# A change to a kernel

A Trainium2 kernel in raw Bass. Each change is traced through the code before it is run; then its result is given, and at the end why.

## The inputs

From the reference program:

~~~python
kernel_name = 'mk_xattn_ffn_d4_seqx_r8_94c0ba'
~~~

The reference program's inputs, by name, type and shape:

~~~text
x: float32 [32, 64, 128]
ctx_1024: float32 [32, 64, 128]
L0_xattn_ln1_g: float32 [128]
L0_xattn_ln1_b: float32 [128]
L0_xattn_ln2_g: float32 [128]
L0_xattn_ln2_b: float32 [128]
L0_xattn_Wq: float32 [128, 1024]
L0_xattn_Wkv: float32 [128, 2048]
L0_xattn_Wo: float32 [1024, 128]
L0_ffn_ln_gamma: float32 [128]
L0_ffn_ln_beta: float32 [128]
L0_ffn_fc1_q: int32 [128, 512]
L0_ffn_fc1_scales: float32 [1, 512]
L0_ffn_fc1_bias: float32 [512]
L0_ffn_fc2_q: int32 [512, 128]
L0_ffn_fc2_scales: float32 [4, 128]
L0_ffn_fc2_bias: float32 [128]
L1_xattn_Wq: float32 [128, 128]
L1_xattn_bq: float32 [128]
L1_xattn_Wk: float32 [128, 128]
L1_xattn_bk: float32 [128]
L1_xattn_Wv: float32 [128, 128]
L1_xattn_bv: float32 [128]
L1_xattn_Wo: float32 [128, 128]
L1_xattn_bo: float32 [128]
L1_ffn_w_r1: float32 [128, 32]
L1_ffn_b_r1: float32 [32]
L1_ffn_w_r2: float32 [32, 8]
L1_ffn_b_r2: float32 [8]
L1_ffn_w_h1: float32 [128, 32]
L1_ffn_b_h1: float32 [32]
L1_ffn_w_h2: float32 [32, 1]
L1_ffn_b_h2: float32 [1]
L1_ffn_expert_w1: float32 [8, 256, 64]
L1_ffn_expert_b1: float32 [8, 64]
L1_ffn_expert_w2: float32 [8, 64, 384]
L1_ffn_expert_b2: float32 [8, 384]
L1_ffn_w_s1: float32 [256, 64]
L1_ffn_b_s1: float32 [64]
L1_ffn_w_s2: float32 [64, 384]
L1_ffn_b_s2: float32 [384]
L1_ffn_shared_weight: float32 []
L1_ffn_w_f1: float32 [128, 256]
L1_ffn_b_f1: float32 [256]
L1_ffn_w_f2: float32 [256, 128]
L1_ffn_b_f2: float32 [128]
L1_ffn_integration_weight: float32 [128]
L1_ffn_mu: float32 [128]
L2_xattn_Wq: float32 [128, 128]
L2_xattn_bq: float32 [128]
L2_xattn_Wk: float32 [128, 128]
L2_xattn_bk: float32 [128]
L2_xattn_Wv: float32 [128, 128]
L2_xattn_bv: float32 [128]
L2_xattn_Wo: float32 [128, 128]
L2_xattn_bo: float32 [128]
L2_ffn_W_in: float32 [128, 512]
L2_ffn_b_in: float32 [512]
L2_ffn_W_out: float32 [512, 128]
L2_ffn_b_out: float32 [128]
L3_xattn_Wq: float32 [128, 128]
L3_xattn_bq: float32 [128]
L3_xattn_Wk: float32 [128, 128]
L3_xattn_bk: float32 [128]
L3_xattn_Wv: float32 [128, 128]
L3_xattn_bv: float32 [128]
L3_xattn_Wo: float32 [128, 128]
L3_xattn_bo: float32 [128]
L3_ffn_gate_w: float32 [8, 128]
L3_ffn_weight: float32 [8, 128, 128]
~~~

## The kernel

This version passes the check below. Parts that the changes do not touch are left out, as marked.

~~~python
from contextlib import ExitStack
import numpy as np
import concourse.bass as bass
from concourse import mybir
F32 = mybir.dt.float32
BF16 = mybir.dt.bfloat16
I32 = mybir.dt.int32
U32 = mybir.dt.uint32
ALU = mybir.AluOpType
ACT = mybir.ActivationFunctionType
AX = mybir.AxisListType
B, S, D = 32, 64, 128
# ... lines 13 to 17 left out
H0, DH0 = 16, 64
# ... lines 19 to 21 left out
F0 = 512
FC = F0 // P
E, HE = 8, 64
EC = E * HE // P
# ... lines 26 to 67 left out
    def before(self, job, t, more=0):
# ... lines 69 to 93 left out
ROWS, NROWS = pack([("f0_b2", D), ("a1_bo", D), ("a2_bo", D), ("a3_bo", D), ("f2_bo", D),
                    ("f0_s1", F0), ("f0_s2", FC * D), ("b_r2", E)])
W0, NW0 = pack([("q", 1024), ("k", 1024), ("v", 1024), ("o", 1024)])
WA, NWA = pack([(f"{a}{w}", D) for a in ("a1", "a2", "a3") for w in "qkvo"])
W1F, NW1F = pack([("e1x", 512), ("e1v", 512), ("e2", EC * 384), ("s1x", HE), ("s1v", HE), ("s2", 384),
                  ("r1", 32), ("r2", E), ("h1", 32), ("h2", P), ("f1", 256), ("f2", 256)])
W2F, NW2F = pack([("in", F0), ("out", F0)])
W3F, NW3F = pack([("gate", E), ("w", E * D)])
CONST, NCONST = pack([("ident", P), ("two", HE), ("head", H2), ("half", 2), ("iota", E), ("m1", P),
                      ("m2", S), ("m3", S), ("sel", EC * P), ("selw", 2 * P)])
def build(nc, A, out, stop=99):
    banks = Banks()
    ctx = ExitStack()
    with ctx:
# ... lines 108 to 126 left out
        w0q = sb("w0q", [P, 2, F0], I32)
# ... lines 128 to 145 left out
        sclA = sb("sclA", [P, H0, D])
        prjB = sb("prjB", [P, H0, D])
        f0w1 = sb("f0w1", [P, F0])
# ... lines 149 to 201 left out
        def sp_load_be2(sp):
            sp.wait_ge(zeroed, 1)
            for q in range(3):
                sp.dma_start(be2[32 * q:32 * q + E, :], A["b_e2"]).then_inc(loaded_be2, 16)
# ... lines 206 to 344 left out
        class Tail:
# ... lines 346 to 400 left out
            def turn(self, pe, t):
                norm, base = (normB, self.base2) if self.double else (normA, self.base)
                k = self.plan.bank("lnt", t)
                fill(pe, self.plan, "lnt", t)
                pe.wait_ge(norm.y_ready, t.times(1, base + 1))
                nc.tensor.transpose(ps(k, P), yln[:, t.n % 2, norm.i, :], ident).then_inc(full[k], 1)
# ... lines 407 to 432 left out
        q0T = carve(2 * H0 * P).rearrange("p (u b h q) -> p u b h q", u=2, b=2, h=H0)
# ... lines 434 to 436 left out
        u0T = carve(2 * H0 * P).rearrange("p (u h q) -> p u h q", u=2, h=H0)
# ... lines 438 to 443 left out
        def a0_pe(pe, step):
# ... lines 445 to 460 left out
            if t.valid(TILES):
# ... lines 462 to 465 left out
                for h in range(H0):
                    m = nc.tensor.matmul(ps(a0.bank("out", t), D), u0T[:, u, h, :], prjB[:, h, :], start=h == 0, stop=h == H0 - 1)
# ... lines 468 to 491 left out
            if t.valid(TILES):
                tail_a0.turn(pe, t)
# ... lines 494 to 555 left out
        def a0_dve(dve, step):
            t = step - 3
            if t.valid(TILES):
                for b in range(2):
                    filled(dve, a0, f"s{b}a", t)
                    filled(dve, a0, f"s{b}b", t)
                    nc.vector.tensor_reduce(negmax0[:, b, :], psum[:, 2 * b:2 * b + 2, :].rearrange("p a (g k) -> p (a g) k", g=4),
                                            AX.X, ALU.max, negate=True).then_inc(a0_max, 1)
# ... lines 564 to 647 left out
        def f0_pe(pe, step):
# ... lines 649 to 669 left out
            if t.valid(TILES):
                tail_f0.turn(pe, t)
# ... lines 672 to 708 left out
        def a1_pe(pe, step):
# ... lines 710 to 743 left out
            t = step - 4
            if t.valid(TILES):
                tail_a1.turn(pe, t)
            t = step - 1
            if t.valid(TILES):
                u, k = t.n % 2, a1.bank("pt", t)
                fill(pe, a1, "pt", t)
                pe.wait_ge(a1_probs, t.times(1, 1))
                nc.tensor.transpose(ps(k, P), p1[:, u, :], ident).then_inc(full[k], 1)
        def a1_act(act, step):
            t = step - 1
            if t.valid(TILES):
                u, k = t.n % 2, a1.bank("s", t)
                act.wait_ge(a1_max, t.times(1, 1))
                nc.scalar.activation(e1[:, u, :], ps(k, P), ACT.Exp, bias=sm1[:, u, 0:1], accum_out=sm1[:, u, 1:2]) \
                    .then_inc(free[k], 1)
            t = step
            if t.valid(TILES):
                u, k = t.n % 2, a1.bank("qk", t)
                if t.n == 0:
                    act.wait_ge(bqs_ready, 3)
                filled(act, a1, "qk", t)
                nc.scalar.activation(qk1[:, u, 0, :], ps(k, P), ACT.Identity, bias=bqs[:, 0:1], scale=D ** -0.5)
                nc.scalar.activation(qk1[:, u, 1, :], ps(k, P, P), ACT.Identity, bias=vec("a1_bk")).then_inc(free[k], 1)
            t = step - 4
            if t.valid(TILES):
                tail_a1.store(act, t)
            t = step - 1
            if t.valid(TILES):
                u, k = t.n % 2, a1.bank("pt", t)
                filled(act, a1, "pt", t)
                nc.scalar.activation(pT1[:, u, :], ps(k, P), ACT.Copy).then_inc(free[k], 1)
        def a1_dve(dve, step):
            t = step - 1
            if t.valid(TILES):
                u, k = t.n % 2, a1.bank("s", t)
                filled(dve, a1, "s", t)
                nc.vector.tensor_reduce(sm1[:, u, 0:1], ps(k, P), AX.X, ALU.max, negate=True).then_inc(a1_max, 1)
            t = step - 2
            if t.valid(TILES):
                u, k = t.n % 2, a1.bank("att", t)
                filled(dve, a1, "att", t)
                nc.vector.scalar_tensor_tensor(out=y1[:, u, :], in0=ps(k, P), scalar=vec("a1_bv"), in1=cols(lnT, t),
                                               op0=ALU.add, op1=ALU.add).then_inc(free[k], 1)
            t = step
            if t.valid(TILES):
                u, k = t.n % 2, a1.bank("v", t)
                filled(dve, a1, "v", t)
                nc.vector.tensor_copy(v1[:, u, :], ps(k, P)).then_inc(free[k], 1)
            t = step - 1
            if t.valid(TILES):
                u = t.n % 2
                stored(dve, a1, "s", t)
                nc.vector.reciprocal(sm1[:, u, 2:3], sm1[:, u, 1:2]).then_inc(a1_rsum, 1)
                dve.wait_ge(a1_rsum, t.times(1, 1))
                nc.vector.tensor_scalar(p1[:, u, :], e1[:, u, :], sm1[:, u, 2:3], None, ALU.mult).then_inc(a1_probs, 1)
            t = step - 3
            if t.valid(TILES):
                tail_a1.add(dve, t)
                tail_a1.apply(dve, t)
        def a1_pool(pool, step):
            t = step
            if t.valid(TILES):
                if t.n == 0:
                    have(pool, "cT")
                if t.n >= 2:
                    filled(pool, a1, "v", t - 2)
                pool.tensor_copy(ctile[:, t.n % 2, :], cols(cT, t)).then_inc(a1_ctile, 1)
            t = step - 3
            if t.valid(TILES):
                tail_a1.root(pool, t)
        pe_parts.append(lambda e: run_steps(e, TILES, 4, lambda s: a1_pe(e, s)))
        act_parts.append(lambda e: e.preload_act_table(ACT.Exp))
        act_parts.append(lambda e: run_steps(e, TILES, 4, lambda s: a1_act(e, s)))
        dve_parts.append(lambda e: run_steps(e, TILES, 4, lambda s: a1_dve(e, s)))
        pool_parts.append(lambda e: run_steps(e, TILES, 4, lambda s: a1_pool(e, s)))
        PAIRS = B * S // C1 // 2
        TC = C1 // P
        SRC = ("s", 0, 1)
        ITER = range(2)
# ... lines 824 to 839 stand in the diff
            return [(s, p) for s in SRC for p in parts(int(x[-1])) if (p == BETA) == (x[1] == "a")]
        JOBS = {"R": ["r1"], "L": ["lg"], "O": ["oh", "wt"], "W": ["cw0", "cw1"], "Z": ["xo"]}
        for it in ITER:
            JOBS[f"H{it}"] = [f"h{it}{c}" for c in range(EC)] + [f"hs{it}"]
            JOBS[f"M{it}"] = [f"m{it}{k}{c}" for k in range(2) for c in range(EC)]
            for x in (f"Ca{it}", f"Cb{it}"):
# ... lines 846 to 852 stand in the diff
        f1_X = carve(2 * C1).rearrange("p (n t) -> p n t", n=2)
        f1_V = carve(2 * C1).rearrange("p (n t) -> p n t", n=2)
        f1_H = carve(2 * EC * C1).rearrange("p (n c t) -> p n c t", n=2, c=EC)
        f1_Hm = carve(2 * 2 * EC * C1).rearrange("p (n k c t) -> p n k c t", n=2, k=2, c=EC)
        f1_bb = carve(2 * 3 * C1).rearrange("p (n s t) -> p n s t", n=2, s=3)
        f1_Hs = w0[:, 0:2 * C1].rearrange("p (n t) -> p n t", n=2)
        f1_cw = w0[:, 2 * C1:8 * C1].rearrange("p (n s t) -> p n s t", n=2, s=3)
        f1_tg = f1_H[:, :, 0:3, :]
        f1_ta = [sclA[:, 0:12, :].rearrange("p h d -> p (h d)").rearrange("p (s t) -> p s t", s=3),
                 prjB[:, 0:12, :].rearrange("p h d -> p (h d)").rearrange("p (s t) -> p s t", s=3)]
        f1_N = [sclA[:, 12:16, :].rearrange("p h d -> p (h d)"),
                prjB[:, 12:16, :].rearrange("p h d -> p (h d)")]
        f1_lb = sb("f1_lb", [P, 2, 3, C1])
        f1_lg = sb("f1_lg", [P, 2, TC, E])
        f1_m8 = sb("f1_m8", [P, 2, TC, 8])
        f1_ix = sb("f1_ix", [P, 2, TC, 8], U32)
        f1_ixf = sb("f1_ixf", [P, 2, TC, 2])
        f1_d = sb("f1_d", [P, 2, TC])
        f1_th = sb("f1_th", [P, 2, TC])
        f1_w = sb("f1_w", [P, 2, TC, 2])
        f1_ohT, f1_oh = over(ctx_tok, [2 * C1, 2 * TC * 96])
        f1_ohT = f1_ohT[0:96, :].bitcast(BF16).rearrange("p (n s t) -> p n s t", n=2, s=2)
        f1_oh = f1_oh.bitcast(BF16).rearrange("p (n i s e) -> p n i s e", n=2, i=TC, s=2)
        f1_wT = w0q[0:2, :, :].bitcast(F32)
        def s1(name):
            return [sem(f"f1_{name}{n}") for n in range(2)]
        f1_xin, f1_gap, f1_tanh, f1_weights, f1_onehot = (s1(x) for x in ("xin", "gap", "tanh", "weights", "onehot"))
        f1_clamped, f1_exped, f1_log, f1_err, f1_beta, f1_betaerr = (
            s1(x) for x in ("clamped", "exped", "log", "err", "beta", "betaerr"))
        f1_v, f1_xnext, f1_x = (s1(x) for x in ("v", "xnext", "x"))
        f1_chain = sem("f1_chain")
        CHAIN = 32
        def f1n(t, per, k):
            k += t.n // 2 * per
            return k if t.pair is None else t.pair * per + k
        def tiles_ready(eng, tail, t):
            eng.wait_ge(free[tail.plan.banks["lnt"][0]], t.times(TC, tail.plan.at["lnt", 0] + TC + 1))
        def w1(name, a=0, b=None, rows_=P):
            s0, n = W1F[name]
            return w1f[0:rows_, s0 + a:s0 + (n if b is None else b)]
        def f1_pe(pe, x, t):
            n = t.n % 2
            it = int(x[-1]) if x[-1].isdigit() else 0
            def start(job):
                fill(pe, f1, job, t)
                return f1.bank(job, t)
            if x == "R":
                k = start("r1")
                pe.wait_ge(f1_xin[n], f1n(t, 1, 1))
                nc.tensor.matmul(psum[0:32, k, :], w1("r1"), f1_X[:, n, :], start=True, stop=True).then_inc(full[k], 1)
            if x == "L":
                k = start("lg")
                stored(pe, f1, "r1", t)
                for i in range(TC):
                    m = nc.tensor.matmul(ps(k, E, E * i), f1_bb[0:32, n, 1, i * P:(i + 1) * P], w1("r2", rows_=32), start=True, stop=True)
                m.then_inc(full[k], 1)
            if x == "O":
                k = start("oh")
                pe.wait_ge(f1_onehot[n], f1n(t, 2, 2))
                bank = psum[0:96, k, :].bitcast(BF16)
                for s in range(2):
                    for i in range(TC):
                        m = nc.tensor.transpose(bank[:, (s * TC + i) * P:(s * TC + i + 1) * P], f1_oh[:, n, i, s, :], identb[:, :])
                m.then_inc(full[k], 1)
                k = start("wt")
                pe.wait_ge(f1_weights[n], f1n(t, 2, 2))
                for i in range(TC):
                    m = nc.tensor.transpose(psum[0:2, k, i * P:(i + 1) * P], f1_w[:, n, i, :], ident)
                m.then_inc(full[k], 1)
            if x == "W":
                stored(pe, f1, "wt", t)
                for s in range(2):
                    k = start(f"cw{s}")
                    nc.tensor.matmul(ps(k), mat(const, CONST, "selw")[0:2, s * P:(s + 1) * P], f1_wT[:, n, :], start=True, stop=True) \
                        .then_inc(full[k], 1)
            if x[0] == "H":
                if it == 0:
                    pe.wait_ge(f1_xin[n], f1n(t, 1, 1))
                else:
                    pe.wait_ge(f1_x[n], f1n(t, 2, 1))
                    pe.wait_ge(f1_v[n], f1n(t, 1, 1))
# ... lines 934 to 940 left out
                    m.then_inc(full[k], 1)
            if x[0] == "M":
                if it == 0:
                    stored(pe, f1, "oh", t)
                for s in range(2):
                    for c in range(EC):
                        k = start(f"m{it}{s}{c}")
                        nc.tensor.matmul(ps(k), selb[:, c, :], f1_ohT[:, n, s, :], start=True, stop=True).then_inc(full[k], 1)
            if x[0] == "C":
                for s, p in controls(x):
                    k = start(f"c{it}{s}{p}")
                    if s == "s":
                        stored(pe, f1, f"hs{it}", t)
                        m = nc.tensor.matmul(ps(k), w1("s2", p * D, (p + 1) * D, HE), f1_Hs[0:HE, n, :], start=True, stop=True)
                    else:
                        nc.tensor.matmul(ps(k), be2b[:, p * D:(p + 1) * D], f1_ohT[:, n, s, :], start=True, stop=False)
                        for c in range(EC):
                            if p == BETA:
                                stored(pe, f1, f"m{it}{s}{c}", t)
                            m = nc.tensor.matmul(ps(k), w1("e2", c * 384 + p * D, c * 384 + (p + 1) * D), f1_Hm[:, n, s, c, :],
                                                 start=False, stop=c == EC - 1)
                    m.then_inc(full[k], 1)
            if x[0] == "F":
                pe.wait_ge(f1_xnext[n], f1n(t, 2, it + 1))
                k = start(f"hh{it}")
                nc.tensor.matmul(psum[0:32, k, :], w1("h1"), f1_N[n], start=True, stop=True).then_inc(full[k], 1)
                for j in range(2):
                    k = start(f"f1{it}{j}")
                    nc.tensor.matmul(ps(k), w1("f1", j * P, (j + 1) * P), f1_N[n], start=True, stop=True).then_inc(full[k], 1)
            if x[0] == "G":
                k = start(f"ha{it}")
                stored(pe, f1, f"hh{it}", t)
                nc.tensor.matmul(ps(k), w1("h2", rows_=32), f1_bb[0:32, n, 0, :], start=True, stop=True).then_inc(full[k], 1)
                k = start(f"f2{it}")
                for j in range(2):
                    stored(pe, f1, f"f1{it}{j}", t)
                    m = nc.tensor.matmul(ps(k), w1("f2", j * D, (j + 1) * D), f1_bb[:, n, 1 + j, :], start=j == 0, stop=j == 1)
                m.then_inc(full[k], 1)
            if x == "Z":
                k = start("xo")
                pe.wait_ge(f1_x[n], f1n(t, 2, 2))
                for i in range(TC):
                    m = nc.tensor.transpose(ps(k, P, i * P), f1_X[:, n, i * P:(i + 1) * P], ident)
                m.then_inc(full[k], 1)
        def f1_act(act, x, t):
            n = t.n % 2
            it = int(x[-1]) if x[-1].isdigit() else 0
            def take(job):
                filled(act, f1, job, t)
                return f1.bank(job, t)
            if x == "R":
                k = take("r1")
                nc.scalar.activation(f1_bb[0:32, n, 1, :], psum[0:32, k, :], ACT.Gelu, bias=vec("b_r1")[0:32, :]).then_inc(free[k], 1)
            if x == "L":
                act.wait_ge(f1_gap[n], f1n(t, 1, 1))
                nc.scalar.activation(f1_th[:, n, :], f1_d[:, n, :], ACT.Tanh, scale=0.5).then_inc(f1_tanh[n], 1)
            if x == "O":
                k = take("oh")
                nc.scalar.activation(f1_ohT[:, n, :, :].rearrange("p s t -> p (s t)"), psum[0:96, k, :].bitcast(BF16), ACT.Copy) \
                    .then_inc(free[k], 1)
                k = take("wt")
                nc.scalar.activation(f1_wT[:, n, :], psum[0:2, k, :], ACT.Copy).then_inc(free[k], 1)
            if x == "W":
                for s in range(2):
                    k = take(f"cw{s}")
                    nc.scalar.activation(f1_cw[:, n, 1 + s, :], ps(k), ACT.Identity, scale=dv("omsw")).then_inc(free[k], 1)
            if x[0] == "H":
                for c in range(EC):
                    k = take(f"h{it}{c}")
                    nc.scalar.activation(f1_H[:, n, c, :], ps(k), ACT.Gelu, bias=vec("b_e1", c)).then_inc(free[k], 1)
                k = take(f"hs{it}")
                nc.scalar.activation(f1_Hs[0:HE, n, :], psum[0:HE, k, :], ACT.Gelu, bias=vec("b_s1")[0:HE, :]).then_inc(free[k], 1)
            if x[0] == "C":
                for s, p in controls(x):
                    i = SRC.index(s)
                    k = take(f"c{it}{s}{p}")
                    if p == BETA:
                        m = nc.scalar.activation(f1_bb[:, n, i, :], ps(k), ACT.Identity, bias=vec("b_s2", BETA) if s == "s" else 0.0)
                    else:
                        o = f1_tg[:, n, i, :] if p == GATE else f1_ta[n][:, i, :]
# ... lines 1021 to 1027 stand in the diff
                act.wait_ge(f1_exped[n], f1n(t, 2, it + 1))
                nc.scalar.activation(f1_lb[:, n, :, :], f1_lb[:, n, :, :], ACT.Ln, bias=1.0).then_inc(f1_log[n], 1)
                act.preload_act_table(ACT.Gelu)
            if x[0] == "F":
                k = take(f"hh{it}")
                nc.scalar.activation(f1_bb[0:32, n, 0, :], psum[0:32, k, :], ACT.Gelu, bias=vec("b_h1")[0:32, :]).then_inc(free[k], 1)
                for j in range(2):
                    k = take(f"f1{it}{j}")
# ... lines 1036 to 1041 stand in the diff
            it = int(x[-1]) if x[-1].isdigit() else 0
            def link(m):
                chain[0] += 1
                m.then_inc(f1_chain, 1)
                dve.wait_ge(f1_chain, chain[0] if t.pair is None else t.pair * CHAIN + chain[0])
            if x == "L":
                k = f1.bank("lg", t)
                filled(dve, f1, "lg", t)
                b_r2 = mat(rows, ROWS, "b_r2").unsqueeze(1).to_broadcast((P, TC, E))
                nc.vector.tensor_tensor(f1_lg[:, n, :, :], ps(k, TC * E).rearrange("p (i e) -> p i e", i=TC), b_r2, ALU.add) \
                    .then_inc(free[k], 1)
                stored(dve, f1, "lg", t)
                carry(dve, "dve")
                for i in range(TC):
                    m = nc.vector.max(f1_m8[:, n, i, :], f1_lg[:, n, i, :])
                link(m)
                nc.vector.tensor_tensor(f1_d[:, n, :], f1_m8[:, n, :, 1], f1_m8[:, n, :, 0], ALU.subtract).then_inc(f1_gap[n], 1)
                for i in range(TC):
                    m = nc.vector.max_index(f1_ix[:, n, i, :], f1_m8[:, n, i, :], f1_lg[:, n, i, :])
                link(m)
                link(nc.vector.tensor_copy(f1_ixf[:, n, :, :], f1_ix[:, n, :, 0:2]))
                iota = mat(const, CONST, "iota").unsqueeze(1).unsqueeze(1).to_broadcast((P, TC, 3, E))
                for s in range(2):
                    o = f1_oh[:, n, :, s, :].rearrange("p i (r e) -> p i r e", r=3)[:, :, :, 0:E]
                    ix = f1_ixf[:, n, :, s:s + 1].unsqueeze(3).to_broadcast((P, TC, 3, E))
                    nc.vector.tensor_tensor(o, iota, ix, ALU.is_equal).then_inc(f1_onehot[n], 1)
                dve.wait_ge(f1_tanh[n], f1n(t, 1, 1))
                for s, sign in ((0, -0.5), (1, 0.5)):
                    nc.vector.tensor_scalar(f1_w[:, n, :, s], f1_th[:, n, :], sign, 0.5, ALU.mult, ALU.add).then_inc(f1_weights[n], 1)
            if x[0] == "M":
                for s in range(2):
                    for c in range(EC):
                        k = f1.bank(f"m{it}{s}{c}", t)
                        if s == 0:
                            stored(dve, f1, f"h{it}{c}", t)
                        filled(dve, f1, f"m{it}{s}{c}", t)
                        nc.vector.tensor_tensor(f1_Hm[:, n, s, c, :], f1_H[:, n, c, :], ps(k), ALU.mult).then_inc(free[k], 1)
            if x[:2] == "Ca":
                if it == 0:
                    dve.wait_ge(f1_xin[n], f1n(t, 1, 1))
                else:
                    dve.wait_ge(f1_x[n], f1n(t, 2, 1))
                nc.vector.tensor_scalar(f1_N[n], f1_X[:, n, :], -1.0, vec("mu"), ALU.mult, ALU.add).then_inc(f1_err[n], 1)
# ... lines 1085 to 1091 stand in the diff
                if it:
                    v = f1_V[:, n, :].unsqueeze(1).to_broadcast((P, 3, C1))
                    link(nc.vector.scalar_tensor_tensor(out=f1_ta[n], in0=f1_ta[n], scalar=1.0, in1=v, op0=ALU.add, op1=ALU.mult))
                dve.wait_ge(f1_log[n], f1n(t, 2, it + 1))
                nc.vector.tensor_tensor(f1_lb[:, n, :, :], f1_bb[:, n, :, :], f1_lb[:, n, :, :], ALU.max).then_inc(f1_beta[n], 1)
                dve.wait_ge(f1_betaerr[n], f1n(t, 2, it + 1))
                if it:
                    link(nc.vector.scalar_tensor_tensor(out=f1_lb[:, n, :, :], in0=f1_ta[n], scalar=0.5, in1=f1_lb[:, n, :, :],
                                                        op0=ALU.mult, op1=ALU.add))
                link(nc.vector.tensor_tensor(f1_lb[:, n, :, :], f1_lb[:, n, :, :], f1_cw[:, n, :, :], ALU.mult))
                link(nc.vector.scalar_tensor_tensor(out=f1_tg[:, n, :, :], in0=f1_tg[:, n, :, :], scalar=1.0, in1=f1_lb[:, n, :, :],
                                                    op0=ALU.add, op1=ALU.mult))
                link(nc.vector.tensor_tensor(f1_tg[:, n, 0, :], f1_tg[:, n, 0, :], f1_tg[:, n, 1, :], ALU.add))
                link(nc.vector.tensor_tensor(f1_tg[:, n, 0, :], f1_tg[:, n, 0, :], f1_tg[:, n, 2, :], ALU.add))
                nc.vector.scalar_tensor_tensor(out=f1_N[n], in0=f1_tg[:, n, 0, :], scalar=0.05, in1=f1_X[:, n, :],
                                               op0=ALU.mult, op1=ALU.add).then_inc(f1_xnext[n], 1)
                if it == 0:
                    link(nc.vector.tensor_tensor(f1_V[:, n, :], f1_lb[:, n, 0, :], f1_lb[:, n, 1, :], ALU.add))
                    nc.vector.tensor_tensor(f1_V[:, n, :], f1_V[:, n, :], f1_lb[:, n, 2, :], ALU.add).then_inc(f1_v[n], 1)
            if x[0] == "G":
                k = f1.bank(f"f2{it}", t)
                filled(dve, f1, f"f2{it}", t)
                if it == 0:
                    dve.wait_ge(f1_v[n], f1n(t, 1, 1))
                nc.vector.tensor_scalar(f1_lb[:, n, 1, :], ps(k), vec("b_f2"), dv("hiw"), ALU.add, ALU.mult).then_inc(free[k], 1)
                stored(dve, f1, f"f2{it}", t)
                stored(dve, f1, f"ha{it}", t)
                link(nc.vector.scalar_tensor_tensor(out=f1_lb[:, n, 1, :], in0=f1_lb[:, n, 0, :], scalar=1.0, in1=f1_lb[:, n, 1, :],
                                                    op0=ALU.add, op1=ALU.mult))
                nc.vector.tensor_tensor(f1_X[:, n, :], f1_X[:, n, :], f1_lb[:, n, 1, :], ALU.add).then_inc(f1_x[n], 1)
            if x == "Z":
                k = f1.bank("xo", t)
                filled(dve, f1, "xo", t)
                nc.vector.tensor_tensor(cols(x_tok, t, C1), cols(x_tok, t, C1), ps(k), ALU.add).then_inc(free[k], 1)
        def f1_pool(pool, x, t):
            n = t.n % 2
# ... lines 1128 to 1134 stand in the diff
                err = f1_N[n].unsqueeze(1).to_broadcast((P, 3, C1))
                pool.tensor_tensor(f1_lb[:, n, :, :], f1_lb[:, n, :, :], err, ALU.mult).then_inc(f1_betaerr[n], 1)
            if x == "Z":
                filled(pool, f1, "xo", t)
        def f1_run(engine, stage):
            chain = [0]
            for x, n in BEFORE:
                stage(x, At(n), chain)
            start = chain[0]
            with engine.Fori(0, PAIRS - 1) as pair:
                for x, n in BODY:
                    stage(x, At(n, pair), chain)
            assert chain[0] - start in (0, CHAIN), chain
            chain[0] = start + (PAIRS - 1) * (chain[0] - start)
            for x, n in AFTER:
                stage(x, At(n), chain)
        n1 = banks.plan([("lnt", 7, 1)], TILES, 1)
        tail_f1 = Tail(n1, [mat(rows, ROWS, "a2_bo")])
        def n1_dve(dve, step):
            t = step
            if t.valid(TILES):
                if t.n == 0:
                    f1_over(dve)
                normA.stats(dve, xt(t), t, tail_f1.base)
                tail_f1.apply(dve, t)
        def n1_pool(pool, step):
            t = step
            if t.valid(TILES):
                tail_f1.root(pool, t)
                tail_f1.add_bias(pool, t)
        def f1_dve_setup(dve):
            dve.wait_ge(f1_derived_ready, 1)
            nc.vector.memset(f1_oh, 0.0)
            for n in range(2):
                nc.vector.tensor_scalar(f1_cw[:, n, 0, :], f1_cw[:, n, 0, :], 0.0, dv("sw"), ALU.mult, ALU.add)
        def f1_pe_first(pe):
            have(pe, "w1f")
            pe.wait_ge(f1_derived_ready, 2)
        pe_parts.append(f1_pe_first)
        pe_parts.append(lambda e: f1_run(e, lambda x, t, c: f1_pe(e, x, t)))
        act_parts.append(lambda e: e.wait_ge(f1_derived_ready, 1))
        act_parts.append(lambda e: e.preload_act_table(ACT.Gelu))
        act_parts.append(lambda e: f1_run(e, lambda x, t, c: f1_act(e, x, t)))
        dve_parts.append(f1_dve_setup)
        dve_parts.append(lambda e: f1_run(e, lambda x, t, c: f1_dve(e, x, t, c)))
        pool_parts.append(lambda e: f1_run(e, lambda x, t, c: f1_pool(e, x, t)))
        pe_parts.append(lambda e: run_steps(e, TILES, 1, lambda s: (s - 1).valid(TILES) and tail_f1.turn(e, s - 1)))
        act_parts.append(lambda e: run_steps(e, TILES, 1, lambda s: (s - 1).valid(TILES) and tail_f1.store(e, s - 1)))
        dve_parts.append(lambda e: run_steps(e, TILES, 1, lambda s: n1_dve(e, s)))
        pool_parts.append(lambda e: run_steps(e, TILES, 1, lambda s: n1_pool(e, s)))
        def f1_over(eng):
            for n in range(2 * PAIRS - 2, 2 * PAIRS):
                stored(eng, f1, "xo", At(n))
        def sp_load_later(sp):
            f1_over(sp)
            for name, dst, src in LATER:
                sp.dma_start(dst, src).then_inc(loaded[name], 16)
        sp_parts.append(sp_load_later)
        PAIR2 = H2 // 2
        used["n"] = 0
        qm = carve(2 * 2 * H2 * S).rearrange("p (u b h q) -> p u b h q", u=2, b=2, h=H2)
        Vx = carve(2 * 2 * D).rearrange("p (u b d) -> p u b d", u=2, b=2)
        q2 = carve(2 * P).rearrange("p (u q) -> p u q", u=2)
        kT2 = carve(2 * P).rearrange("p (u k) -> p u k", u=2)
        vT2 = carve(2 * 2 * P).rearrange("p (u b r k) -> p u b r k", u=2, b=2, r=2)
        e2 = carve(2 * 2 * PAIR2 * S).rearrange("p (u b g k) -> p u b g k", u=2, b=2, g=PAIR2)
        pT2 = carve(2 * 4 * P).rearrange("p (b j q) -> p b j q", b=2, j=4)
        o2 = carve(2 * 2 * D).rearrange("p (u b d) -> p u b d", u=2, b=2)
        oT2 = carve(P)
        max2 = carve(2 * PAIR2).rearrange("p (b g) -> p b g", b=2)
        sum2 = carve(2 * PAIR2).rearrange("p (b g) -> p b g", b=2)
        rsum2 = carve(2 * PAIR2).rearrange("p (b g) -> p b g", b=2)
        rsm2 = carve(2 * PAIR2 * 2).rearrange("p (g r) -> p g r", r=2)
        def attention(n, before, bias):
            a = banks.plan([("s0", 0, 2), ("s1", 1, 2), ("av", 4, 4), ("vt", 5, 2), ("out", 6, 6), ("cb", 5, 5),
                            ("qkv", 6, 0), ("t0", 2, 3), ("t1", 3, 3), ("lnt", 7, 8)], TILES, 8)
            tail = Tail(a, bias)
            cleared, spread, maxed, exped, summed, inverted, masked, scaled = (
                sem(f"a{n}_{x}") for x in ("cleared", "spread", "max", "exp", "sum", "rsum", "masked", "scaled"))
            def on_pe(pe, step):
# ... lines 1215 to 1279 left out
                if t.valid(TILES):
                    tail.turn(pe, t)
# ... lines 1282 to 1321 left out
            def on_dve(dve, step):
                t = step - 2
                if t.valid(TILES):
                    for b in range(2):
                        k = a.bank(f"s{b}", t)
                        filled(dve, a, f"s{b}", t)
                        nc.vector.tensor_reduce(max2[:, b, :], ps(k).rearrange("p (g k) -> p g k", g=PAIR2), AX.X, ALU.max).then_inc(maxed, 1)
# ... lines 1329 to 1340 left out
                if t.valid(TILES):
                    dve.wait_ge(exped, t.times(2, 2))
                    nc.vector.tensor_reduce(sum2, e2[:, t.n % 2, :, :, :], AX.X, ALU.add).then_inc(summed, 1)
# ... lines 1344 to 1406 left out
        win2 = carve(F0)
        win2t = carve(F0).rearrange("p (c k) -> p c k", c=FC)
        wout2 = carve(F0).rearrange("p (c d) -> p c d", c=FC)
# ... lines 1410 to 1425 left out
        def f2_dve_first(dve):
# ... lines 1427 to 1431 left out
            def top(name, plan, job, done):
                k = plan.bank(job, T0)
                filled(dve, plan, job, T0)
                nc.vector.tensor_reduce(sm(name)[0:1, :], psum[0:1, k, 0:P], AX.X, ALU.max).then_inc(done, 1)
# ... lines 1436 to 1446 left out
            for name, w, inv, scale in (("in", win2t, "win_inv", "win_scale"), ("out", wout2, "wout_inv", "wout_scale")):
                raw = mat(w2f, W2F, name).rearrange("p (c k) -> p c k", c=FC)
                link(nc.vector.tensor_reduce(sm(inv), raw, AX.X, ALU.max, apply_absolute_value=True))
# ... lines 1450 to 1462 left out
            nc.vector.tensor_reduce(sm("x_max"), lnT[:, :], AX.X, ALU.max, apply_absolute_value=True).then_inc(f2_xmax, 1)
# ... lines 1464 to 1470 left out
            for i in range(CHUNKS):
                for c in range(FC):
                    stored(dve, f2h, f"h{i}{c}", T0)
                m = nc.vector.tensor_reduce(sm("h_maxes", FC * i, FC), hid2[:, :, i * C1:(i + 1) * C1], AX.X, ALU.max,
                                            apply_absolute_value=True)
            link(m)
            nc.vector.tensor_reduce(sm("h_max"), sm("h_maxes"), AX.X, ALU.max).then_inc(f2_hmax, 1)
# ... lines 1478 to 1515 left out
        def f2_pe(pe, step):
# ... lines 1517 to 1525 left out
            if t.valid(TILES):
                tail_f2.turn(pe, t)
# ... lines 1528 to 1566 left out
        prod3 = carve(2 * E * D).rearrange("p (u e d) -> p u e d", u=2, e=E)
        y3 = carve(2 * D).rearrange("p (u d) -> p u d", u=2)
        lg3, m3, w3, oh3 = (carve(TILES * E).rearrange("p (t e) -> p t e", e=E) for _ in range(4))
        ix3 = carve(TILES * E).bitcast(U32).rearrange("p (t e) -> p t e", e=E)
# ... lines 1571 to 1574 left out
        def f3_pe_first(pe):
# ... lines 1576 to 1578 left out
            for n in range(TILES):
                m = nc.tensor.matmul(ps(4, E, n * E), lnT[:, n * P:(n + 1) * P], mat(w3f, W3F, "gate"), start=True, stop=True)
# ... lines 1581 to 1584 left out
        def f3_dve_first(dve):
# ... lines 1586 to 1591 left out
            nc.vector.tensor_copy(lg3, ps(4, TILES * E)).then_inc(free[4], 1)
# ... lines 1593 to 1605 left out
            iota = mat(const, CONST, "iota").unsqueeze(1).to_broadcast((P, TILES, E))
            for k, (o, w) in enumerate(((w3, w03), (oh3, w13))):
                link(nc.vector.tensor_tensor(o, iota, ixf3[:, :, k:k + 1].to_broadcast((P, TILES, E)), ALU.is_equal))
                link(nc.vector.tensor_tensor(o, o, w.unsqueeze(2).to_broadcast((P, TILES, E)), ALU.mult))
# ... lines 1610 to 1626 left out
        def f3_dve(dve, step):
            t = step - 1
            if t.valid(TILES):
# ... lines 1630 to 1634 left out
                w = w3[:, t.n, :] if t.pair is None else w3.rearrange("p t e -> p (t e)")[:, bass.ds(t.times(E), E)]
                nc.vector.tensor_tensor(prod3[:, u, :, :], psum[:, 2 * u:2 * u + 2, :].rearrange("p a (e d) -> p (a e) d", d=D),
                                        w.unsqueeze(2).to_broadcast((P, E, D)), ALU.mult).then_inc(f3_scaled, 1)
# ... lines 1638 to 1706 left out
def _constants():
# ... lines 1708 to 1716 left out
    return _columns(CONST, NCONST, {
        "ident": np.eye(P), "two": (p[:, None] % S == np.arange(S)[None, :]), "head": (p[:, None] // DH2 == np.arange(H2)[None, :]),
        "half": (p[:, None] // S == np.arange(2)[None, :]), "iota": np.tile(np.arange(E), (P, 1)),
# ... lines 1720 to 1723 left out
def kernel(**i):
# ... lines 1725 to 1740 left out
    e1 = i[f1 + "expert_w1"].transpose(1, 0, 2).reshape(2 * D, E * HE)
    arrays = {
# ... lines 1743 to 1749 left out
        "wa": _columns(WA, NWA, {f"{n}{w}": i[f"{a}W{w}"].T for n, a in (("a1", a1), ("a2", a2), ("a3", a3)) for w in "qkvo"}),
        "w1f": _columns(W1F, NW1F, {
            "e1x": e1[:D], "e1v": e1[D:], "e2": _chunks(i[f1 + "expert_w2"].reshape(E * HE, 3 * D), EC),
# ... lines 1753 to 1757 left out
        "w3f": _columns(W3F, NW3F, {"gate": i["L3_ffn_gate_w"].T, "w": i["L3_ffn_weight"].transpose(1, 0, 2).reshape(D, E * D)}),
# ... lines 1759 to 1771 left out
~~~

## The check

Each version is built for the chip and then run in the instruction-level simulator with its race detector on. The run must end, and the outputs must be finite and agree with the reference within bounds. A version can fail by a data race, a semaphore race, a deadlock, NaN or inf, wrong values, a read of memory that it has not written, or a refusal by the build. The simulator fills memory that was never written with NaN and refuses most reads of bytes that still belong to an earlier tile.

## Change 1, to the kernel above

~~~diff
--- before.py
+++ after.py
@@ -824,16 +824,18 @@
         ALPHA, BETA, GATE = range(3)
         def parts(it):
             return (BETA, GATE) if it == 0 else (ALPHA, BETA, GATE)
-        FIRST = ["X", "R", "H0", "L", "O", "W", "M0", "Ca0"]
-        SECOND = ["H1", "M1", "Ca1"]
-        def pair_stages(n, following):
-            a, b, c = n, n + 1, n + 2
-            return ([(x, b) for x in FIRST] + [("F0", a), ("G0", a), ("Cb0", b)]
-                    + [(x, a) for x in SECOND] + [("F0", b), ("G0", b), ("Cb1", a)]
-                    + [(x, b) for x in SECOND] + [("F1", a), ("G1", a), ("Z", a), ("Cb1", b)]
-                    + ([(x, c) for x in FIRST] if following else []) + [("F1", b), ("G1", b), ("Z", b)]
-                    + ([("Cb0", c)] if following else []))
-        BEFORE = [(x, 0) for x in FIRST + ["Cb0"]]
+        def turn(new, it, old, it_old):
+            return ([(x, new) for x in (("R", "H0", "L") if it == 0 else ("H1",))] + [(f"D{it_old}", old)]
+                    + [(x, new) for x in (("O", "W", "M0") if it == 0 else ("M1",))] + [(f"E{it_old}", old)]
+                    + [(f"Ca{it}", new), (f"Cb{it}", new)] + [(f"F{it_old}", old), (f"G{it_old}", old)])
+        def pair_stages(a, following):
+            b = a + 1
+            stages = turn(b, 0, a, 0) + turn(a, 1, b, 0) + turn(b, 1, a, 1) + [("Z", a)]
+            if following:
+                return stages + [("X", a + 2)] + turn(a + 2, 0, b, 1) + [("Z", b), ("X", a + 3)]
+            return stages + [(x, b) for x in ("D1", "E1", "F1", "G1", "Z")]
+        OWN = ["R", "H0", "L", "O", "W", "M0", "Ca0", "Cb0", "F0", "G0", "H1", "M1", "Ca1", "Cb1", "F1", "G1", "Z"]
+        BEFORE = [("X", 0), ("X", 1)] + [(x, 0) for x in OWN[:8]]
         BODY = pair_stages(0, True)
         AFTER = pair_stages(2 * (PAIRS - 1), False)
         def controls(x):
@@ -846,7 +848,6 @@
                 JOBS[x] = [f"c{it}{s}{p}" for s, p in controls(x)]
             JOBS[f"F{it}"] = [f"hh{it}", f"f1{it}0", f"f1{it}1"]
             JOBS[f"G{it}"] = [f"ha{it}", f"f2{it}"]
-        OWN = FIRST + ["F0", "G0", "Cb0"] + SECOND + ["F1", "G1", "Z", "Cb1"]
         places = {(job, n): 4 * n + i % 4 for n in range(2) for i, job in enumerate(j for x in OWN for j in JOBS.get(x, []))}
         f1 = banks.plan_chunks(JOBS, places, BEFORE, BODY, AFTER, PAIRS)
         used["n"] = 0
@@ -1021,7 +1022,7 @@
                         bias = (dv("hbg") if p == GATE else dv("hba")) if s == "s" else 0.0
                         m = nc.scalar.activation(o, ps(k), ACT.Tanh, bias=bias, scale=0.5)
                     m.then_inc(free[k], 1)
-            if x[:2] == "Cb":
+            if x[0] == "D":
                 act.preload_act_table_set("natural_log_exp_and_others")
                 act.wait_ge(f1_clamped[n], f1n(t, 2, it + 1))
                 nc.scalar.activation(f1_lb[:, n, :, :], f1_lb[:, n, :, :], ACT.Exp).then_inc(f1_exped[n], 1)
@@ -1036,6 +1037,8 @@
                     nc.scalar.activation(f1_bb[:, n, 1 + j, :], ps(k), ACT.Gelu, bias=vec("b_f1", j)).then_inc(free[k], 1)
             if x[0] == "G":
                 k = take(f"ha{it}")
+                if it == 0:
+                    act.wait_ge(f1_v[n], f1n(t, 1, 1))
                 nc.scalar.activation(f1_lb[:, n, 0, :], ps(k), ACT.Tanh, bias=dv("hbh2"), scale=0.5).then_inc(free[k], 1)
         def f1_dve(dve, x, t, chain):
             n = t.n % 2
@@ -1085,7 +1088,7 @@
                 for s in SRC:
                     stored(dve, f1, f"c{it}{s}{BETA}", t)
                 nc.vector.tensor_scalar(f1_lb[:, n, :, :], f1_bb[:, n, :, :], 40.0, None, ALU.min).then_inc(f1_clamped[n], 1)
-            if x[:2] == "Cb":
+            if x[0] == "E":
                 for s in SRC:
                     for p in parts(it):
                         stored(dve, f1, f"c{it}{s}{p}", t)
@@ -1128,7 +1131,7 @@
             if x == "X":
                 tiles_ready(pool, tail_a1, t)
                 pool.tensor_copy(f1_X[:, n, :], cols(lnT, t, C1)).then_inc(f1_xin[n], 1)
-            if x[:2] == "Cb":
+            if x[0] == "E":
                 it = int(x[-1])
                 pool.wait_ge(f1_err[n], f1n(t, 2, it + 1))
                 pool.wait_ge(f1_beta[n], f1n(t, 2, it + 1))
~~~

### Trace

1. The diff, hunk by hunk.
 - Stage lists: `FIRST`, `SECOND` and the old `pair_stages` go. `turn` interleaves a new chunk's stages with an old chunk's `D`, `E`, `F`, `G`. `OWN` and `BEFORE` are rebuilt, and `X` 1 moves into `BEFORE`.
 - The old `OWN` line goes, so `places` (banks 4n + i % 4) follows the new order.
 - ACT: the Exp/Ln part moves from `Cb` to `D`, on `f1_lb`, `f1_clamped`, `f1_exped` and `f1_log`.
 - ACT `G`: a new wait on `f1_v[n]` for it 0.
 - DVE: the control arithmetic moves from `Cb` to `E`.
 - Pool: the beta-error product moves from `Cb` to `E`.

2. Is every stage of every chunk still run once? `PAIRS` = 2048/512/2 = 2, so the body runs for pair 0 only.
 - `BEFORE`: X0, X1, then chunk 0 from R to Cb0.
 - Body, a=0, b=1: R,H0,L of 1; D0 of 0; O,W,M0 of 1; E0 of 0; Ca0,Cb0 of 1; F0,G0 of 0. Then H1 of 0; D0 of 1; M1 of 0; E0 of 1; Ca1,Cb1 of 0; F0,G0 of 1. Then H1 of 1; D1 of 0; M1 of 1; E1 of 0; Ca1,Cb1 of 1; F1,G1,Z of 0. Then X2; the first half of chunk 2 around D1,E1,F1,G1 of 1; Z of 1; X3.
 - `AFTER`, a=2: the same three turns and Z of 2, then D1,E1,F1,G1,Z of 3.
 Each chunk gets each stage once, in its own order, and the body ends in the state that `BEFORE` leaves.

3. Does the `CHAIN` assertion hold? Links: L 3; E0 4+1 = 5; E1 1+1+4 = 6; G 1 each. That makes 3+5+6+2 = 16 per chunk. The body holds two of each stage, so 32 = `CHAIN`. Other engines link nothing and give 0.

4. Do the counts fit the moved stages? `f1n` adds `t.n // 2 * per`. X1 gives `f1_xin[1]` = 1, and R of 1 waits for 1+0+pair = 1. X2 makes `f1_xin[0]` 2, and R of At(2, pair 0) waits for 2. X3 makes `f1_xin[1]` 2, and `AFTER` waits for 2 with t.n = 3. `At(3, pair)` is a new argument; `f1n` handles it, and 2·0+3 = 3 is the last chunk, so `cols(lnT, t, C1)` stays inside. `At` and `cols` themselves are left out.

5. Is `f1_X[n]` overwritten too early? Pool's Z runs `filled(pool, f1, "xo", t)` directly before X2 or X3. The transposes of `xo` follow `pe.wait_ge(f1_x[n], f1n(t, 2, 2))`, so earlier PE and DVE uses of that chunk are done. X1 in `BEFORE` no longer sits behind the chunk 0 beta product on Pool. It runs right after X0, with `tiles_ready` asking for chunk 1's own tiles. Could columns 512 to 1023 of the carved area still serve a1? Pool reaches X1 only after `tail_a1.root` of the last tile, which follows the last tile's attention output through DVE. What a1 carves and what still uses it then is left out, so no fault is shown here.

6. Does `f1_lb[n]` survive the split? Ca clamps into it and increments `f1_clamped`. D waits for that count, runs Exp, waits on `f1_exped`, and runs Ln with `f1_log`. E waits on `f1_log`, takes the max, and Pool multiplies after `f1_beta`; DVE waits on `f1_betaerr`. Only chunks of the other parity run between Ca and E, and they use the other n.

7. Can ACT's Tanh in G0 overwrite `f1_lb[:, n, 0, :]` while DVE still adds it into `f1_V`? `f1_xnext` is raised before the two V adds, so F0 and `ha0` can outrun them. The second add raises `f1_v`, after `link` on the first, and the new `act.wait_ge(f1_v[n], f1n(t, 1, 1))` stands ahead of the Tanh. In G1 there are no V adds, and the last `f1_lb` reader is linked before `f1_xnext`, which F1 waits for. Closed. DVE's own write of slot 1 waits on `f1_v`, and Ca1 waits on `f1_x` before clamping.

8. Are the held `f1_bb` and `f1_tg` intact at E? E's max reads `f1_bb[n]` written in Ca. F rewrites it only after `f1_xnext[n]`, which follows the max. `f1_tg` lies on `f1_H[:, :, 0:3, :]`. The gate of "s" waits only for `hs`, but PE first runs Ca, whose `stored(pe, f1, f"m{it}{s}{c}", t)` covers every DVE read of `f1_H`. H1 refills `f1_H` only after `f1_x`, past E0. H0 of the next chunk waits on `f1_xin`, which follows Z.

9. Is `f1_N` free? Ca's error is read by Pool before DVE overwrites it, since E waits on `f1_betaerr` first. F reads the new value on PE. Ca1 waits on `f1_x`, which follows `f2` and `ha`, hence the matmuls on `f1_N`. Ca0 of chunk 2 waits on `f1_xin`. `f1_ta[n]` is read in E1, and the next write of that n is a chunk later.

10. Are the PE-read copies safe? `f1_Hm` is rewritten after a new `m` is filled; the Trainium skill states that matmuls complete in program order, so older C matmuls are done. The same covers `f1_Hs`, `f1_ohT` and `f1_wT`. W of chunk 2 writes `f1_cw[0]` only after R of 2, past E1 of 0.

11. Can the banks lock? Jobs per chunk: 1+5+1+2+2+8+3+3+3+2 up to G0, then 5+8+3+6+3+2+1, in all 58. Each parity keeps four banks. Every engine walks one stage list, and each wait names an earlier stage or an earlier step of the same one: E goes DVE beta, Pool product, DVE; G goes `ha`, then `f2`. Cb1's six jobs are consumed by ACT in `controls` order. No cycle appears. `plan_chunks` is left out; it receives the new lists and the matching `places`.

12. Is the activation set right? The Trainium skill says that a function missing from the active set writes garbage, but that a compiler pass places the needed loads. D selects the exp-and-ln set and restores Gelu at its end, as the moved lines did, so Copy, Identity and Tanh follow under the same set as in the earlier order.

13. Weighing. The riskiest new access is ACT's Tanh into `f1_lb[:, n, 0, :]` while the V sum may be open, and `act.wait_ge(f1_v[n], f1n(t, 1, 1))` closes it. The residual doubt is X1 ahead of chunk 0's beta product, over carved bytes whose earlier users are not printed. The forecast is a pass.

Verdict before the run: it passes the check (chance of passing: 83 in 100).

### Result

The version passed the check.

## Why change 1 passed

A near version failed with a data race:

~~~text
RaceCondition: Single-core race (core 0)
WRITE(f1_lb) without proper synchronization with prior op READ(f1_lb) which is DVE instruction #711, but this WRITE is only synchronized with DVE instructions through #710.
Prior Instruction I-6531 : DVE TensorTensor out=[dt.float32@arena_set+1024:[[17920, 128], [1, 512]]] in=[dt.float32@f1_lb_set:[[3072, 128], [1, 512]], dt.float32@f1_lb_set+512:[[3072, 128], [1, 512]]] op=AluOpType.add  update:S[f1_chain]++1
[cut]
~~~

From that version to this one:

~~~diff
--- before.py
+++ after.py
@@ -1038,4 +1038,6 @@
             if x[0] == "G":
                 k = take(f"ha{it}")
+                if it == 0:
+                    act.wait_ge(f1_v[n], f1n(t, 1, 1))
                 nc.scalar.activation(f1_lb[:, n, 0, :], ps(k), ACT.Tanh, bias=dv("hbh2"), scale=0.5).then_inc(free[k], 1)
         def f1_dve(dve, x, t, chain):
~~~

It could most easily have broken in `f1_V`. For iteration 0, stage E increments `f1_xnext` before DVE runs the two V adds. That count alone starts F0, then `ha0`, then ACT's Tanh into `f1_lb[:, n, 0, :]`, which the first V add reads. The added `act.wait_ge(f1_v[n], f1n(t, 1, 1))` holds the Tanh until the second add has incremented `f1_v`; that add follows `link` on the first.

The near version lacks only that wait. Its message names the prior read as DVE #711, an add of `f1_lb` and `f1_lb`+512 that updates `f1_chain`, and says the write is ordered only through #710. By the code, #710 is likely the `f1_xnext` instruction and the cut writer likely the Tanh.

In the kernel before the change the Tanh had no such wait either. There, FIRST or SECOND of the other chunk lay between Cb0 and G0. Before G0, ACT took control banks filled after PE's `stored(pe, f1, f"m{it}{s}{c}", t)`, which waits for DVE work later than the adds. The change moves M0 or M1 ahead of E0, so that cover goes.

Rule, from message and code: a write needs a wait reaching through the last reader, when that reader runs on another engine.​

On a chip. No chip run of this version is shown, and a pass in the simulator leaves that open.

The trace in hindsight. The forecast was right, and step 7 decided it: it found that F0 and `ha0` can outrun the V adds and closed this with the new wait. The near version's run bears it out. Recounted: 16 links per chunk and 32 per body, 30 jobs up to G0 and 58 in all. Steps 4, 5 and 11 rested in part on left-out lines (`At` and `cols`, what a1 carves, `plan_chunks`). The pass settles those doubts, X1 moved into `BEFORE` included, for the simulator alone. The trace did not say what had protected the V adds in the old order.

To carry over. When a stage is moved in a software pipeline, check each read placed after the semaphore increment that releases its buffer's next writer: another stage's waits may have been covering it.
